# Two-slot buffer for the sigmoid steps in both Vector passes of the up projection

A Trainium2 kernel in raw Bass, reviewed for correctness before it was run.

## The reference

~~~python
import numpy as np
import jax
import jax.numpy as jnp
def _softmax(x, axis=-1):
    return jax.nn.softmax(x, axis=axis)
def _gelu(x):
    return jax.nn.gelu(x, approximate=True)
def _silu(x):
    return jax.nn.silu(x)
def _sigmoid(x):
    return jax.nn.sigmoid(x)
def _layernorm(x, axis=-1, eps=1e-05):
    m = jnp.mean(x, axis=axis, keepdims=True)
    v = jnp.var(x, axis=axis, keepdims=True)
    return (x - m) / jnp.sqrt(v + eps)
def _scatter_add(tgt, idx, src, axis=0):
    return tgt.at[idx].add(src)
def _segment_sum(src, seg, n):
    return jax.ops.segment_sum(src, seg, n)
kernel_name = 'mk_xattn_ffn_d1_seqx_r2_a51e40'
def setup_inputs(seed: int=0):
    np.random.seed(seed)
    _w = jnp.asarray
    def _rec_inputs():
        import jax
        import jax.numpy as jnp
        _rk = jax.random.key(seed)
        x = 7.22e-05 + 1 * jax.random.normal(jax.random.fold_in(_rk, 1), (16, 256, 512), jnp.float32)
        _lenS = 256 - jax.random.randint(jax.random.fold_in(_rk, 7), (16,), 0, max(1, 256 // 4) + 1, jnp.int32)
        _lenS2 = 256 - jax.random.randint(jax.random.fold_in(_rk, 8), (16,), 0, max(1, 256 // 4) + 1, jnp.int32)
        _ctx_1024P = jax.random.normal(jax.random.fold_in(_rk, 11), (16, 16, 512), jnp.float32)
        _ctx_1024c = jax.random.dirichlet(jax.random.fold_in(_rk, 511), 0.3 * jnp.ones((16,), jnp.float32), (16, 256))
        _ctx_1024t = jnp.einsum('bsk,bkd->bsd', _ctx_1024c, _ctx_1024P)
        _ctx_1024t = _ctx_1024t * jax.lax.rsqrt(jnp.mean(jnp.square(_ctx_1024t)) + 1e-12) * 0.953939
        ctx_1024 = 4.13588e-05 + 0.999923 * (_ctx_1024t + 0.3 * jax.random.normal(jax.random.fold_in(_rk, 611), (16, 256, 512), jnp.float32))
        return (x, ctx_1024)
    x, ctx_1024 = _rec_inputs()
    def _L0_xattn_setup():
        import jax, jax.numpy as jnp
        import numpy as np
        import math
        B, S, D, H = (4, 1024, 512, 16)
        HD = D // H
        def _rope_tables(seq_len, dim, base=10000.0):
            half = dim // 2
            inv_freq = 1.0 / base ** (jnp.arange(half, dtype=jnp.float32) / half)
            angles = jnp.arange(seq_len, dtype=jnp.float32)[:, None] * inv_freq[None, :]
            return (jnp.cos(angles), jnp.sin(angles))
        def _apply_rope(x, cos, sin):
            half = x.shape[-1] // 2
            x1, x2 = (x[..., :half], x[..., half:])
            c = cos[None, None, :, :]
            s = sin[None, None, :, :]
            return jnp.concatenate([x1 * c - x2 * s, x1 * s + x2 * c], axis=-1)
        key = jax.random.key(seed)
        ks = jax.random.split(key, 7)
        sc = 1.0 / math.sqrt(D)
        return {'Q': jax.random.normal(ks[0], (B, S, D), jnp.float32), 'K': jax.random.normal(ks[1], (B, S, D), jnp.float32), 'V': jax.random.normal(ks[2], (B, S, D), jnp.float32), 'Wq': jax.random.normal(ks[3], (D, D), jnp.float32) * sc, 'bq': jnp.zeros((D,), jnp.float32), 'Wk': jax.random.normal(ks[4], (D, D), jnp.float32) * sc, 'bk': jnp.zeros((D,), jnp.float32), 'Wv': jax.random.normal(ks[5], (D, D), jnp.float32) * sc, 'bv': jnp.zeros((D,), jnp.float32), 'Wo': jax.random.normal(ks[6], (D, D), jnp.float32) * sc, 'bo': jnp.zeros((D,), jnp.float32)}
    _L0_xattn_all = _L0_xattn_setup()
    _L0_xattn_in = {k: v for k, v in _L0_xattn_all.items() if k in ('Wq', 'bq', 'Wk', 'bk', 'Wv', 'bv', 'Wo', 'bo')}
    del _L0_xattn_all
    def _L0_ffn_setup():
        import jax, jax.numpy as jnp
        import numpy as np
        BLOCK = 32
        W_BITS = 4
        ACT_BITS = 16
        def act_qdq(x):
            qmax = 2.0 ** (ACT_BITS - 1) - 1.0
            scale = jnp.maximum(jnp.max(jnp.abs(x)) / qmax, 1e-12)
            return jnp.clip(jnp.round(x / scale), -qmax - 1.0, qmax) * scale
        def fixed_qdq_u16(x):
            scale = 1.0 / 65536.0
            return jnp.clip(jnp.round(x / scale), 0.0, 65535.0) * scale
        def lpbq_dequant(w):
            O, I = w.shape
            qmax = 2.0 ** (W_BITS - 1) - 1.0
            wb = w.reshape(O, I // BLOCK, BLOCK)
            s = jnp.maximum(jnp.max(jnp.abs(wb), axis=-1, keepdims=True) / qmax, 1e-12)
            wq = jnp.clip(jnp.round(wb / s), -qmax - 1.0, qmax) * s
            return wq.reshape(O, I)
        key = jax.random.key(seed)
        k1, k2, k3, k4 = jax.random.split(key, 4)
        B, S, H, I = (2, 2048, 512, 1536)
        x = jax.random.normal(k1, (B, S, H), jnp.float32)
        w_gate = jax.random.normal(k2, (I, H), jnp.float32) * 0.02
        w_up = jax.random.normal(k3, (I, H), jnp.float32) * 0.02
        w_down = jax.random.normal(k4, (H, I), jnp.float32) * 0.02
        return {'x': x, 'w_gate': w_gate, 'w_up': w_up, 'w_down': w_down}
    _L0_ffn_all = _L0_ffn_setup()
    _L0_ffn_in = {k: v for k, v in _L0_ffn_all.items() if k in ('w_gate', 'w_up', 'w_down')}
    del _L0_ffn_all
    return {'x': x, 'ctx_1024': ctx_1024, 'L0_xattn_Wq': _L0_xattn_in['Wq'], 'L0_xattn_bq': _L0_xattn_in['bq'], 'L0_xattn_Wk': _L0_xattn_in['Wk'], 'L0_xattn_bk': _L0_xattn_in['bk'], 'L0_xattn_Wv': _L0_xattn_in['Wv'], 'L0_xattn_bv': _L0_xattn_in['bv'], 'L0_xattn_Wo': _L0_xattn_in['Wo'], 'L0_xattn_bo': _L0_xattn_in['bo'], 'L0_ffn_w_gate': _L0_ffn_in['w_gate'], 'L0_ffn_w_up': _L0_ffn_in['w_up'], 'L0_ffn_w_down': _L0_ffn_in['w_down']}
def reference(x, ctx_1024, L0_xattn_Wq, L0_xattn_bq, L0_xattn_Wk, L0_xattn_bk, L0_xattn_Wv, L0_xattn_bv, L0_xattn_Wo, L0_xattn_bo, L0_ffn_w_gate, L0_ffn_w_up, L0_ffn_w_down):
    import jax
    import jax.numpy as jnp
    def _L0_xattn_ref(Q, K, V, Wq, bq, Wk, bk, Wv, bv, Wo, bo):
        import jax, jax.numpy as jnp
        import numpy as np
        import math
        B, S, D, H = (4, 1024, 512, 16)
        HD = D // H
        def _rope_tables(seq_len, dim, base=10000.0):
            half = dim // 2
            inv_freq = 1.0 / base ** (jnp.arange(half, dtype=jnp.float32) / half)
            angles = jnp.arange(seq_len, dtype=jnp.float32)[:, None] * inv_freq[None, :]
            return (jnp.cos(angles), jnp.sin(angles))
        def _apply_rope(x, cos, sin):
            half = x.shape[-1] // 2
            x1, x2 = (x[..., :half], x[..., half:])
            c = cos[None, None, :, :]
            s = sin[None, None, :, :]
            return jnp.concatenate([x1 * c - x2 * s, x1 * s + x2 * c], axis=-1)
        bs, n, _ = Q.shape
        q = (Q @ Wq.T + bq).reshape(bs, n, H, HD).transpose(0, 2, 1, 3)
        k = (K @ Wk.T + bk).reshape(bs, n, H, HD).transpose(0, 2, 1, 3)
        v = (V @ Wv.T + bv).reshape(bs, n, H, HD).transpose(0, 2, 1, 3)
        cos, sin = _rope_tables(n, HD)
        q = _apply_rope(q, cos, sin)
        k = _apply_rope(k, cos, sin)
        scores = jnp.einsum('bhqd,bhkd->bhqk', q, k) / math.sqrt(HD)
        causal = jnp.tril(jnp.ones((n, n), dtype=bool))
        scores = jnp.where(causal[None, None], scores, -jnp.inf)
        probs = jax.nn.softmax(scores, axis=-1)
        out = jnp.einsum('bhqk,bhkd->bhqd', probs, v)
        out = out.transpose(0, 2, 1, 3).reshape(bs, n, D)
        return out @ Wo.T + bo
    def _L0_ffn_ref(x, w_gate, w_up, w_down):
        import jax, jax.numpy as jnp
        import numpy as np
        BLOCK = 32
        W_BITS = 4
        ACT_BITS = 16
        def act_qdq(x):
            qmax = 2.0 ** (ACT_BITS - 1) - 1.0
            scale = jnp.maximum(jnp.max(jnp.abs(x)) / qmax, 1e-12)
            return jnp.clip(jnp.round(x / scale), -qmax - 1.0, qmax) * scale
        def fixed_qdq_u16(x):
            scale = 1.0 / 65536.0
            return jnp.clip(jnp.round(x / scale), 0.0, 65535.0) * scale
        def lpbq_dequant(w):
            O, I = w.shape
            qmax = 2.0 ** (W_BITS - 1) - 1.0
            wb = w.reshape(O, I // BLOCK, BLOCK)
            s = jnp.maximum(jnp.max(jnp.abs(wb), axis=-1, keepdims=True) / qmax, 1e-12)
            wq = jnp.clip(jnp.round(wb / s), -qmax - 1.0, qmax) * s
            return wq.reshape(O, I)
        x = act_qdq(x)
        up = act_qdq(x @ lpbq_dequant(w_up).T)
        gate = act_qdq(x @ lpbq_dequant(w_gate).T)
        sig = fixed_qdq_u16(jax.nn.sigmoid(gate))
        gate = act_qdq(gate * sig)
        o = act_qdq(gate * up)
        return o @ lpbq_dequant(w_down).T
    x = x + _L0_xattn_ref(_layernorm(x, axis=-1), ctx_1024, ctx_1024, L0_xattn_Wq, L0_xattn_bq, L0_xattn_Wk, L0_xattn_bk, L0_xattn_Wv, L0_xattn_bv, L0_xattn_Wo, L0_xattn_bo)
    x = x + _L0_ffn_ref(_layernorm(x, axis=-1), L0_ffn_w_gate, L0_ffn_w_up, L0_ffn_w_down)
    return x
_drawn_inputs = setup_inputs
def setup_inputs(seed=0):
    import zlib
    import numpy as np
    out = dict(_drawn_inputs(seed))
    spreads = {'L0_xattn_bq': (0.0, 0.433),
     'L0_xattn_bk': (0.0, 0.8),
     'L0_xattn_bv': (0.0, 0.1),
     'L0_xattn_bo': (0.0, 0.1)}
    factors = {}
    for name, (base, spread) in spreads.items():
        noise = np.random.default_rng([zlib.crc32(name.encode()), seed]).standard_normal(out[name].shape)
        drawn = base * np.exp(spread * noise) if base else spread * noise
        out[name] = jnp.asarray(drawn.astype(out[name].dtype))
    for name, factor in factors.items():
        out[name] = (out[name] * factor).astype(out[name].dtype)
    return out
~~~

## The kernel before

This version failed with a data race:

~~~text
RaceCondition: Single-core race (core 0)
WRITE(up_sig_steps) without proper synchronization with prior op READ(up_sig_steps) which is DVE instruction #1535, but this WRITE is only synchronized with DVE instructions through #1534.
Prior Instruction I-9124 : DVE TENSOR_TENSOR_REDUCE_MULT_MAX out=[dt.float32@up_chain_set:[[4096, 128], [1, 1024]], dt.float32@up_act_peaks_set:[[16, 128], [1, 1]]] in=[dt.int16@up_size_set:[[2048, 128], [1, 1024]], dt.uint16@up_sig_steps_set:[[1024, 128], [1, 1024]], 0, 1] isa_opcode=174 verify=True op_name=TENSOR_TENSOR_REDUCE_MULT_MAX rd1_en=True subdim=0 shape=CustomDveShape.TTSS imm2=0.0 row=1 perf_max=0 stateful=False 
Current Instruction I-9128 : DVE TensorScalarPtr wait:S[up_sig_ready]>=R[DVE_tmp_9125] out=[dt.uint16@up_sig_steps_set:[[1024, 128], [1, 1024]]] in=[dt.float32@up_chain_set+1024:[[4096, 128], [1, 1024]], 65536, 65535] op0=AluOpType.mult reverse0=False op1=AluOpType.min reverse1=False apply_transpose=False is_tensor_scalar_addr=False is_scalar_tensor_tensor=False is_tensor_tensor_scan=False negate_second_output=False  update:S[up_dve_step]++1
~~~

Parts that the change does not touch are left out, as marked.

~~~python
from contextlib import ExitStack, contextmanager
import concourse.bass as bass
from concourse import mybir
ALU = mybir.AluOpType
ACT = mybir.ActivationFunctionType
AX = mybir.AxisListType
F32 = mybir.dt.float32
F16 = mybir.dt.float16
BF16 = mybir.dt.bfloat16
I32 = mybir.dt.int32
I16 = mybir.dt.int16
U16 = mybir.dt.uint16
REDUCE = bass.bass_isa.ReduceOp
P = 128
BATCH, SEQ, D = 16, 256, 512
HEADS, HD = 16, 32
INNER = 1536
DC = D // P
TT = SEQ // P
IC = INNER // P
HG = P // HD
GROUPS = HEADS // HG
QBLOCK = 32
LN_EPS = 1e-5
STEP_FLOOR = 1e-12
TINY = 1e-30
EXPONENT = 0x7F800000
MAGIC = 1.5 * 2.0 ** 23
SCORE_SCALE = float(HD) ** -0.5
MASKED = -1e30
WMAX = 7.0
QMAX = 32767.0
SIG = 65536.0
HALF_TURN = [(k + HD // 2) % HD for k in range(HD)]
MATS = ("q", "k", "v", "o", "gate", "up", "down", "ctx")
MQ, MK, MV, MO, MG, MU, MD, MC = range(8)
# ... lines 37 to 76 left out
def prepare(nc, io, keep):
    CH, RB = 4, 4
    n_ffn, n_ctx = 3 * IC // CH, BATCH * TT // CH
    n_peak = 4 + n_ffn + n_ctx
    with ExitStack() as ctx:
        def buf(name, shape, dt):
            return ctx.enter_context(nc.sbuf_tensor(name, shape, dt))
        def sem(name):
            return ctx.enter_context(nc.semaphore(name))
# ... lines 86 to 97 left out
        banks = ctx.enter_context(nc.psum_tensor("prep_banks", [P, 4, D], F32))
        bias_bank = ctx.enter_context(nc.psum_tensor("bias_bank", [P, D], F32))
# ... lines 100 to 223 left out
        def _(act):
            act.wait_ge(scales_ready, 1)
            for u in range(4 * DC):
# ... lines 227 to 231 left out
                act.activation(keep["attn_hi"][:, m, :, r * P:(r + 1) * P], src, ACT.Copy,
                               scale=keep["inv"][:, m:m + 1]).then_inc(hi_ready, 1)
def turn_steps(i_in, nxt, nxt2, prev, weights=False):
    steps = []
# ... lines 236 to 273 left out
UNITS = 3
BODY = IC // UNITS
# ... lines 276 to 288 left out
def attend(nc, io, keep):
    RING = 4
    FILLS = 4 * GROUPS + TT + 2 * TT + TT + GROUPS + TT + UNITS
    with ExitStack() as ctx:
        def buf(name, shape, dt):
            return ctx.enter_context(nc.sbuf_tensor(name, shape, dt))
        def sem(name):
            return ctx.enter_context(nc.semaphore(name))
# ... lines 297 to 337 left out
        score_banks = ctx.enter_context(nc.psum_tensor("score_banks", [P, HG, D], F32))
        banks = ctx.enter_context(nc.psum_tensor("ring_banks", [P, RING, D], F32))
# ... lines 340 to 441 left out
        def _(dve):
# ... lines 443 to 478 left out
            def turn(i, steps, par):
# ... lines 480 to 486 left out
                for s, g in steps:
# ... lines 488 to 494 left out
                    if s == "quantise":
# ... lines 496 to 502 left out
                        link(dve.tensor_tensor(q, w, per_step[:, :].unsqueeze(2).to_broadcast([P, D // QBLOCK, QBLOCK]),
                                               ALU.mult))
                        link(dve.tensor_scalar(q, q, MAGIC, MAGIC + WMAX, ALU.add, ALU.min))
                        link(dve.tensor_scalar(st, st, inv_now[:, :], None, ALU.mult))
                        dve.tensor_scalar(q, q, MAGIC - WMAX - 1.0, MAGIC, ALU.max, ALU.subtract).then_inc(w_rounded, 1)
# ... lines 508 to 593 left out
        def _(act):
# ... lines 595 to 601 left out
            def exps(i, g):
                act.wait_ge(max_ready, i * GROUPS + (g + 1))
                for h in range(HG):
                    for part, (lo, hi) in enumerate(((0, P), (P, 3 * P))):
                        last = act.activation(prob[:, g % 2, h, lo:hi], score_banks[:, h, lo:hi], ACT.Exp,
                                              bias=neg_max[:, part, h:h + 1], scale=SCORE_SCALE,
                                              accum_out=row_sum[:, g % 2, part, h:h + 1])
                last.then_inc(exped, 1)
            def turn(i, steps, par):
                pending = None
                for s, g in steps:
# ... lines 613 to 615 left out
                    if s == "turn":
                        for k in range(2 * TT):
# ... lines 618 to 623 left out
                            else:
                                act.activation(ct[:, 0, :, t * P:(t + 1) * P], src, ACT.Copy,
                                               scale=keep["inv"][:, MC:MC + 1]).then_inc(turn_hi, 1)
                    if s == "value":
                        for t in range(TT):
# ... lines 629 to 637 left out
                    if s == "query_key":
# ... lines 639 to 641 left out
                        act.activation(raw[:, g % 2, 0, :], banks[:, b, 0:SEQ], ACT.Identity,
                                       bias=keep["bqk"][:, g:g + 1], scale=keep["back"][:, 0:1])
                        act.activation(raw[:, g % 2, 1, :], banks[:, b, SEQ:2 * SEQ], ACT.Identity,
                                       bias=keep["bqk"][:, DC + g:DC + g + 1],
                                       scale=keep["back"][:, 1:2]).then_inc(emptied[b], 1)
                    if s == "scores":
                        pending = (i, g)
# ... lines 649 to 744 left out
                            f = slice(h * HD, (h + 1) * HD)
                            pe.matmul(score_banks[:, h, P:3 * P], qk[f, g, 0, P:2 * P], qk[f, g, 1, :],
                                      start=False, stop=False)
                        for h in range(HG):
                            last = pe.matmul(score_banks[:, h, :].rearrange("p (a c) -> p a c", c=2 * P)[:, :, 0:P],
                                             keep["ident_b"][:, :], keep["mask"][:, :], start=False, stop=True)
                        last.then_inc(scored, 1)
                    if s == "turn_p":
                        ib = i - 1 if g == GROUPS - 1 else i
                        pe.wait_ge(normed, ib * GROUPS + (g + 1))
                        outs = []
                        for half in range(2):
                            b, n = fill()
                            for h in range(2):
                                for q in range(TT):
                                    last = pe.transpose(banks[:, b, h * SEQ + q * P:h * SEQ + (q + 1) * P],
                                                        prob[:, g % 2, 2 * half + h, q * P:(q + 1) * P], ident[:, :])
                            last.then_inc(filled[b], 1)
                            outs.append((b, n + 1))
                        b, n = fill()
                        for h in range(HG):
                            last = pe.transpose(banks[:, b, h * P:(h + 1) * P], prob[:, g % 2, h, 2 * P:3 * P], ident[:, :])
                        last.then_inc(filled[b], 1)
                        outs.append((b, n + 1))
                    if s == "apply":
                        vp = v[:, 1 - par if g == GROUPS - 1 else par]
                        b, n = fill()
                        for k, n_out in outs:
                            pe.wait_ge(emptied[k], n_out)
                        for h in range(HG):
                            cols = slice((g * HG + h) * HD, (g * HG + h + 1) * HD)
                            pe.matmul(banks[h * HD:(h + 1) * HD, b, 0:SEQ], vp[:, 0, cols], pt0[:, h, :],
                                      start=True, stop=False)
                        for h in range(HG):
                            cols = slice((g * HG + h) * HD, (g * HG + h + 1) * HD)
                            last = pe.matmul(banks[h * HD:(h + 1) * HD, b, P:SEQ], vp[:, 1, cols], pt1[:, h, :],
                                             start=False, stop=True)
                        last.then_inc(filled[b], 1)
                        heads_out = (b, n + 1)
                    if s == "out":
                        pe.wait_ge(emptied[heads_out[0]], heads_out[1])
                        for t in range(TT):
                            b, n = fill()
                            tile = slice(t * P, (t + 1) * P)
                            three(banks[:, b, :], [((ot[:, 0, c, tile], ot[:, 1, c, tile]),
                                                    (attn_hi[:, MO, c, :], attn_lo[:, MO, c, :]))
                                                   for c in range(DC)]).then_inc(filled[b], 1)
                    if s == "turn_x2":
                        pe.wait_ge(xn2_ready, i)
                        for t in range(TT):
                            b, n = fill()
                            for c in range(DC):
                                last = pe.transpose(banks[:, b, c * P:(c + 1) * P], xn2[:, t, c * P:(c + 1) * P], ident[:, :])
                            last.then_inc(filled[b], 1)
            turns(pe, turn, [(f, FILLS, RING) for f in ring.fills])
N = 512
TOK = BATCH * SEQ
NG = TOK // N
W2 = 2 * N
PIECES = TOK // W2
def hold(eng, sem, value, held):
    eng.wait_ge(sem, value)
    eng.sem_inc(held, 1)
class Scales:
    names = ("top", "x_step", "x_per", "g_step", "g_per", "a_step", "a_per", "a_unit", "a_fold",
             "u_step", "u_per", "o_step", "o_per", "o_unit", "o_fold", "g_back", "u_back", "d_back")
    def __init__(self, tile):
        self.tile = tile
    def __getitem__(self, name):
        k = self.names.index(name)
        return self.tile[:, k:k + 1]
def quantum(dve, link, sc, what, unit=None):
    if unit is not None:
        link(dve.tensor_tensor(sc["top"], sc["top"], unit, ALU.mult))
    link(dve.tensor_scalar(sc[what + "_step"], sc["top"], 1.0 / QMAX, STEP_FLOOR, ALU.mult, ALU.max))
    link(dve.reciprocal(sc[what + "_per"], sc[what + "_step"]))
def project(nc, io, keep, sc, xq, qg, phase):
    up = phase == "up"
    turns_of_2 = IC // 2
    with ExitStack() as ctx:
        def buf(name, shape, dt):
            return ctx.enter_context(nc.sbuf_tensor(f"{phase}_{name}", shape, dt))
        def sem(name):
            return ctx.enter_context(nc.semaphore(f"{phase}_{name}"))
        ST, CB = 2, 4
        w = buf("w", [P, 2, 2, DC, P], F16)
        stage = buf("stage", [P, ST, W2], F32)
        peaks = buf("peaks", [P, 2 * PIECES], F32)
        if up:
            chain = buf("chain", [P, CB, W2], F32)
            sig_steps = buf("sig_steps", [P, W2], U16)
            size = buf("size", [P, CB // 2, W2], I16)
            act_peaks = buf("act_peaks", [P, 4 * PIECES], F32)
        else:
            xt_in = buf("xt_in", [P, 2, DC, N], F32)
            x_steps = buf("x_steps", [P, DC, N], I16)
        banks = ctx.enter_context(nc.psum_tensor(f"{phase}_banks", [P, 4, 2, N], F32))
        w_in = [sem(f"w_in{b}") for b in range(2)]
        xt_loaded = [sem(f"xt_loaded{b}") for b in range(2)]
        xq_ready = sem("xq_ready")
        filled, staged, peaked = sem("filled"), sem("staged"), sem("peaked")
        stored = [sem(f"stored{b}") for b in range(ST)]
        joined, top_ready, scales_ready = sem("joined"), sem("top_ready"), sem("scales_ready")
        joined2, top2_ready, scales2_ready = sem("joined2"), sem("top2_ready"), sem("scales2_ready")
        chain_in = [sem(f"chain_in{b}") for b in range(CB)]
        steps_ready, sig_ready, act_done, act_steps = sem("steps_ready"), sem("sig_ready"), sem("act_done"), sem("act_steps")
        dve_step, held_act, held_dve = sem("dve_step"), sem("held_act"), sem("held_dve")
        block = ctx.enter_context(nc.Block())
        dst = (io["ups"] if up else io["gates"]).rearrange("m p (j c) -> m p j c", c=W2)
        gates = io["gates"].rearrange("(k a) p (j c) -> k p a j c", c=W2, a=4)
        w_units = io["w_parts"][IC:2 * IC] if up else io["w_parts"][0:IC]
        run_peak = keep["run_peak"]
        act_run = keep["act_peak"]
        @block.sync
        def _(sp):
            for b in range(2):
                sp.dma_start(w[:, b], w_units[b]).then_inc(w_in[b], 16)
            if not up:
                for n in range(NG):
                    if n >= 2:
                        sp.wait_ge(xq_ready, n - 1)
                    for j in range(N // SEQ):
                        sp.dma_start(xt_in[:, n % 2, :, j * SEQ:(j + 1) * SEQ],
                                     io["xt2"][n * (N // SEQ) + j]).then_inc(xt_loaded[n % 2], 16)
            piece, used = Tally(), [Tally(), Tally()]
            fills = Tally()
            def store_all(i):
                for a in range(2):
                    for j in range(PIECES):
                        sp.wait_ge(staged, piece.next())
                        sp.dma_start(row(dst, i * 2 + a)[:, j, :], stage[:, j % ST, :]).then_inc(stored[j % ST], 16)
            def weights(i, b):
                sp.wait_ge(filled, fills.value)
                sp.dma_start(w[:, b], row(w_units, i * 2 + (2 + b))).then_inc(w_in[b], 16)
            acts = Tally()
            n_chain = 4 * PIECES
            def turn(i, second, more, chain_first):
                c = 0
                for a in range(2):
                    for j in range(PIECES):
                        if up and not second:
                            for _ in range(2):
                                if chain_first and c < CB:
                                    pass
                                else:
                                    sp.wait_ge(act_done, acts.next())
                                q, r = divmod(c, PIECES)
                                g = row(gates, i)[:, q, r, :]
                                sp.dma_start(chain[:, c % CB, :], g).then_inc(chain_in[c % CB], 16)
                                c += 1
                        sp.wait_ge(staged, piece.next())
                        sp.dma_start(row(dst, i * 2 + a)[:, j, :], stage[:, j % ST, :]).then_inc(stored[j % ST], 16)
                    fills.value = fills.value + PIECES
                    fills.made += 1
                    if more:
                        weights(i, a)
            third = turns_of_2 // 2
            if up:
                turn(0, False, True, True)
                with loop(sp, 1, third, [(piece, 2 * PIECES), (acts, n_chain)]) as i:
                    fills.value = i * (2 * PIECES)
                    turn(i, False, True, False)
                with loop(sp, third, turns_of_2 - 1, [(piece, 2 * PIECES)]) as i:
                    fills.value = i * (2 * PIECES)
                    turn(i, True, True, False)
            else:
                with loop(sp, 0, turns_of_2 - 1, [(piece, 2 * PIECES)]) as i:
                    fills.value = i * (2 * PIECES)
                    turn(i, True, True, False)
            turn(turns_of_2 - 1, True, False, False)
            for b in range(ST):
                sp.wait_ge(stored[b], 16 * (IC * PIECES // ST + 1))
        @block.tensor
        def _(pe):
            weights_in = [Tally(by=16), Tally(by=16)]
            emptied = Tally(-4)
            def turn(i, first):
                for a in range(2):
                    pe.wait_ge(w_in[a], weights_in[a].next())
                    for j in range(PIECES):
                        if first and a == 0:
# ... lines 926 to 945 left out
        def _(act):
# ... lines 947 to 953 left out
            def evacuate(j):
# ... lines 955 to 957 left out
                act.activation(stage[:, j % ST, :], banks[:, j].rearrange("p h n -> p (h n)"), ACT.Copy,
                               scale=back).then_inc(staged, 1)
            per_turn = [(fills, 2 * PIECES), (free, 2 * PIECES)] + [(t, 2 * PIECES // ST) for t in store]
            if not up:
# ... lines 962 to 967 left out
            steps, sigs, acts = Tally(), Tally(), Tally()
            def piece_of(k, c):
                q, r = divmod(c, PIECES)
                start = k * (4 * TOK) + (q * TOK + r * W2)
                return qg[:, bass.ds(start, W2)]
            third = turns_of_2 // 2
            n_chain = 4 * PIECES
            with loop(act, 0, third, per_turn + [(t, n_chain // CB) for t in loads] + [(steps, n_chain)]) as i:
                c = 0
                for a in range(2):
                    for j in range(PIECES):
                        evacuate(j)
                        for _ in range(2):
                            b = c % CB
                            hold(act, chain_in[b], loads[b].next(), held_act)
                            if c % 2 == 0:
                                act.activation(size[:, c % CB // 2, :], chain[:, b, :], ACT.Abs, scale=sc["g_per"])
                            act.activation(piece_of(i, c), chain[:, b, :], ACT.Copy, scale=sc["g_per"]).then_inc(steps_ready, 1)
                            hold(act, steps_ready, steps.next(), held_act)
                            act.activation(chain[:, b, :], piece_of(i, c), ACT.Sigmoid,
                                           scale=sc["g_step"]).then_inc(sig_ready, 1)
                            c += 1
            act.wait_ge(scales2_ready, 1)
            act.sem_inc(act_steps, 1)
            last_act = [None]
            done2 = Tally(IC * PIECES)
            def steps_of(k, c):
                hold(act, act_done, done2.next(), held_act)
                act.activation(piece_of(k, c), chain[:, c % CB, :], ACT.Copy, scale=sc["a_fold"]).then_inc(act_steps, 1)
            with loop(act, 0, third, per_turn + [(done2, n_chain)]) as i:
                c = 0
                for a in range(2):
                    for j in range(PIECES):
                        evacuate(j)
                        for _ in range(2):
                            act.activation(chain[:, c % CB, :], piece_of(i, c), ACT.Sigmoid,
                                           scale=sc["g_step"]).then_inc(sig_ready, 1)
                            if c > 0:
                                steps_of(i, c - 1)
                            c += 1
                steps_of(i, c - 1)
        @block.gpsimd
        def _(pool):
            pool.wait_ge(joined, 1)
            pool.partition_all_reduce(sc["top"], run_peak[:, 0:1], P, REDUCE.max).then_inc(top_ready, 1)
            if up:
                pool.wait_ge(joined2, 1)
                pool.partition_all_reduce(sc["top"], act_run[:, 0:1], P, REDUCE.max).then_inc(top2_ready, 1)
        @block.vector
        def _(dve):
            done = Tally()
            def link(ins):
                ins.then_inc(dve_step, 1)
                dve.wait_ge(dve_step, done.next())
            pieces = Tally()
            if not up:
                dve.tensor_copy(run_peak[:, 0:1], keep["x2_peak"][:, :]).then_inc(joined, 1)
                dve.wait_ge(top_ready, 1)
                quantum(dve, link, sc, "x")
                link(dve.tensor_tensor(sc["g_back"], sc["x_step"], keep["half"][:, MG:MG + 1], ALU.mult))
                link(dve.memset(run_peak[:, :], 0.0))
                dve.tensor_tensor(sc["u_back"], sc["x_step"], keep["half"][:, MU:MU + 1], ALU.mult).then_inc(scales_ready, 1)
                for n in range(NG):
                    dve.wait_ge(xt_loaded[n % 2], 16 * (N // SEQ) * (n // 2 + 1))
                    if n > 0:
                        dve.wait_ge(xq_ready, n)
                    link(dve.tensor_scalar(x_steps[:, :, :], xt_in[:, n % 2], sc["x_per"], None, ALU.mult))
                    link(dve.tensor_copy(xq[:, 0, n], x_steps[:, :, :]))
                    dve.tensor_tensor(xq[:, 1, n], x_steps[:, :, :], xq[:, 0, n], ALU.subtract).then_inc(xq_ready, 1)
            else:
                link(dve.tensor_reduce(run_peak[:, 0:1], run_peak[:, :], AX.X, ALU.max))
                link(dve.memset(act_run[:, :], 0.0))
                dve.tensor_copy(act_run[:, 0:1], act_run[:, 0:1]).then_inc(joined, 1)
                dve.wait_ge(top_ready, 1)
                link(dve.memset(run_peak[:, :], 0.0))
                quantum(dve, link, sc, "g")
                dve.tensor_scalar(sc["a_unit"], sc["g_step"], 1.0 / SIG, None, ALU.mult).then_inc(scales_ready, 1)
                dve.wait_ge(scales_ready, 1)
            def peak_of(a, j):
                dve.wait_ge(staged, pieces.next())
                dve.tensor_reduce(peaks[:, a * PIECES + j:a * PIECES + j + 1], stage[:, j % ST, :], AX.X, ALU.max,
                                  apply_absolute_value=True).then_inc(peaked, 1)
            all_peaks = Tally(ST)
            def join():
                for _ in range(2 * PIECES):
                    all_peaks.next()
                dve.wait_ge(peaked, all_peaks.value)
                link(dve.tensor_tensor(run_peak[:, :], run_peak[:, :], peaks[:, :], ALU.max))
            per_turn = [(pieces, 2 * PIECES), (all_peaks, 2 * PIECES)]
            if not up:
                with loop(dve, 0, turns_of_2, per_turn + [(done, 1)]):
                    for a in range(2):
                        for j in range(PIECES):
                            peak_of(a, j)
                    join()
                return
            sigs, acts, freed = Tally(), Tally(), Tally()
            def piece_of(k, c):
                q, r = divmod(c, PIECES)
                return qg[:, bass.ds(k * (4 * TOK) + (q * TOK + r * W2), W2)]
            third = turns_of_2 // 2
            n_chain = 4 * PIECES
            with loop(dve, 0, third, per_turn + [(done, n_chain + n_chain // 2 + 2), (sigs, n_chain), (acts, n_chain)]) as i:
                c = 0
                for a in range(2):
                    for j in range(PIECES):
                        peak_of(a, j)
                        for _ in range(2):
                            b = c % CB
                            dve.wait_ge(sig_ready, sigs.next())
                            link(dve.tensor_scalar(sig_steps[:, :], chain[:, b, :], SIG, SIG - 1.0, ALU.mult, ALU.min))
                            if c % 2 == 0:
                                dve.sem_inc(held_dve, 1)
                                dve.tensor_tensor_reduce(out=chain[:, b, :], in0=size[:, c % CB // 2, :],
                                                         in1=sig_steps[:, :], scale=1.0, scalar=0.0, op0=ALU.mult,
                                                         op1=ALU.max, accum_out=act_peaks[:, c:c + 1]).then_inc(act_done, 1)
                            else:
                                link(dve.tensor_tensor(chain[:, b, :], piece_of(i, c), sig_steps[:, :], ALU.mult))
                                dve.tensor_reduce(act_peaks[:, c:c + 1], chain[:, b, :], AX.X, ALU.max,
                                                  apply_absolute_value=True).then_inc(act_done, 1)
                            acts.next()
                            c += 1
                dve.wait_ge(act_done, acts.value)
                link(dve.tensor_tensor(act_run[:, :], act_run[:, :], act_peaks[:, :], ALU.max))
                join()
            link(dve.tensor_reduce(act_run[:, 0:1], act_run[:, :], AX.X, ALU.max))
            dve.tensor_copy(act_run[:, 1:2], act_run[:, 0:1]).then_inc(joined2, 1)
            dve.wait_ge(top2_ready, 1)
            quantum(dve, link, sc, "a", unit=sc["a_unit"])
            dve.tensor_tensor(sc["a_fold"], sc["a_unit"], sc["a_per"], ALU.mult).then_inc(scales2_ready, 1)
            written = Tally(IC * PIECES)
            with loop(dve, 0, third, per_turn + [(done, n_chain + 1), (sigs, n_chain), (written, n_chain)]) as i:
                c = 0
                for a in range(2):
                    for j in range(PIECES):
                        peak_of(a, j)
                        for _ in range(2):
                            b = c % CB
                            dve.wait_ge(act_done, written.value)
                            dve.wait_ge(sig_ready, sigs.next())
                            link(dve.tensor_scalar(sig_steps[:, :], chain[:, b, :], SIG, SIG - 1.0, ALU.mult, ALU.min))
                            written.next()
                            dve.tensor_tensor(chain[:, b, :], piece_of(i, c), sig_steps[:, :],
                                              ALU.mult).then_inc(act_done, 1)
                            c += 1
                join()
def find_product_peak(nc, io, keep, sc, qg):
    CB = 4
    with ExitStack() as ctx:
        def buf(name, shape, dt):
            return ctx.enter_context(nc.sbuf_tensor("peak_" + name, shape, dt))
        def sem(name):
            return ctx.enter_context(nc.semaphore("peak_" + name))
        u = buf("u", [P, CB, W2], F32)
        u_steps = buf("u_steps", [P, PIECES, W2], I16)
        a_size = buf("a_size", [P, PIECES // 2, W2], I16)
        product = buf("product", [P, 2, W2], F32)
        peaks = buf("peaks", [P, PIECES], F32)
        u_in = [sem(f"u_in{b}") for b in range(CB)]
        joined, top_ready, scales_ready = sem("joined"), sem("top_ready"), sem("scales_ready")
        steps_ready, steps_used = sem("steps_ready"), sem("steps_used")
        joined2, top2_ready = sem("joined2"), sem("top2_ready")
        dve_step, held = sem("dve_step"), sem("held")
        block = ctx.enter_context(nc.Block())
        ups = io["ups"].rearrange("m p (j c) -> m p j c", c=W2)
        run_peak = keep["run_peak"]
        @block.sync
        def _(sp):
            sp.dma_start(keep["w_down"][:, :, :, :, :],
                         io["w_parts"][2 * IC:3 * IC].rearrange("u p a c o -> p u a c o")).then_inc(keep["w_down_in"], 16)
            used = Tally()
            for j in range(PIECES):
                sp.dma_start(u[:, j, :], ups[0][:, j, :]).then_inc(u_in[j], 16)
            with loop(sp, 1, IC, [(used, PIECES)]) as m:
                for j in range(PIECES):
                    sp.wait_ge(steps_ready, used.next())
                    sp.dma_start(u[:, j, :], row(ups, m)[:, j, :]).then_inc(u_in[j], 16)
            sp.wait_ge(keep["w_down_in"], 16)
        @block.scalar
        def _(act):
            act.sem_inc(steps_used, PIECES)
            act.wait_ge(scales_ready, 1)
            loads, free = [Tally(by=16) for _ in range(CB)], Tally()
            with loop(act, 0, IC, [(t, 1) for t in loads] + [(free, PIECES)]) as m:
                for j in range(PIECES):
                    act.wait_ge(u_in[j], loads[j].next())
                    act.wait_ge(steps_used, free.next())
                    if j % 2:
                        act.activation(u_steps[:, j, :], u[:, j, :], ACT.Copy, scale=sc["u_per"]).then_inc(steps_ready, 1)
                    else:
                        act.activation(u_steps[:, j, :], u[:, j, :], ACT.Abs, scale=sc["u_per"])
                        act.activation(a_size[:, j // 2, :], qg[:, bass.ds(m * TOK + j * W2, W2)], ACT.Abs).then_inc(steps_ready, 1)
        @block.gpsimd
        def _(pool):
            pool.wait_ge(joined, 1)
            pool.partition_all_reduce(sc["top"], run_peak[:, 0:1], P, REDUCE.max).then_inc(top_ready, 1)
            pool.wait_ge(joined2, 1)
            pool.partition_all_reduce(sc["top"], run_peak[:, 0:1], P, REDUCE.max).then_inc(top2_ready, 1)
        @block.vector
        def _(dve):
            done = Tally()
            def link(ins):
                ins.then_inc(dve_step, 1)
                dve.wait_ge(dve_step, done.next())
            link(dve.tensor_reduce(run_peak[:, 0:1], run_peak[:, :], AX.X, ALU.max))
            dve.tensor_copy(run_peak[:, 1:2], run_peak[:, 0:1]).then_inc(joined, 1)
            dve.wait_ge(top_ready, 1)
            link(dve.memset(run_peak[:, :], 0.0))
            quantum(dve, link, sc, "u")
            dve.tensor_tensor(sc["o_unit"], sc["a_step"], sc["u_step"], ALU.mult).then_inc(scales_ready, 1)
            ready = Tally()
            with loop(dve, 0, IC, [(done, PIECES // 2 + 1), (ready, PIECES)]) as m:
                for j in range(PIECES):
                    dve.wait_ge(steps_ready, ready.next())
                    dve.wait_ge(steps_used, ready.value + 2)
                    if j % 2 == 0:
                        dve.sem_inc(held, 1)
                    if j % 2:
                        link(dve.tensor_tensor(product[:, 1, :], qg[:, bass.ds(m * TOK + j * W2, W2)], u_steps[:, j, :],
                                               ALU.mult))
                        dve.tensor_reduce(peaks[:, j:j + 1], product[:, 1, :], AX.X, ALU.max,
                                          apply_absolute_value=True).then_inc(steps_used, 1)
                    else:
                        dve.tensor_tensor_reduce(out=product[:, 0, :], in0=a_size[:, j // 2, :], in1=u_steps[:, j, :], scale=1.0,
                                                 scalar=0.0, op0=ALU.mult, op1=ALU.max,
                                                 accum_out=peaks[:, j:j + 1]).then_inc(steps_used, 1)
                dve.wait_ge(steps_used, ready.value + PIECES)
                link(dve.tensor_tensor(run_peak[:, 0:PIECES], run_peak[:, 0:PIECES], peaks[:, :], ALU.max))
            link(dve.tensor_reduce(run_peak[:, 0:1], run_peak[:, 0:PIECES], AX.X, ALU.max))
            dve.tensor_copy(run_peak[:, 1:2], run_peak[:, 0:1]).then_inc(joined2, 1)
            dve.wait_ge(top2_ready, 1)
            quantum(dve, link, sc, "o", unit=sc["o_unit"])
            link(dve.tensor_tensor(sc["o_fold"], sc["o_unit"], sc["o_per"], ALU.mult))
            link(dve.tensor_tensor(sc["d_back"], sc["o_step"], keep["half"][:, MD:MD + 1], ALU.mult))
def project_down(nc, io, keep, sc, qg):
    PR = IC // 2
    UB = 3
    TG = N // P
    with ExitStack() as ctx:
        def buf(name, shape, dt):
            return ctx.enter_context(nc.sbuf_tensor("down_" + name, shape, dt))
        def sem(name):
            return ctx.enter_context(nc.semaphore("down_" + name))
# ... lines 1211 to 1216 left out
        banks = ctx.enter_context(nc.psum_tensor("down_banks", [P, TG, D], F32))
# ... lines 1218 to 1272 left out
        def _(act):
            loads = [Tally(by=16) for _ in range(UB)]
            free_u, made, free_o = Tally(-2), Tally(), Tally(-2)
            def u_of(q, first):
# ... lines 1277 to 1280 left out
                else:
                    act.wait_ge(multiplied, free_u.next())
                act.activation(u_steps[:, q % 2], u[:, b], ACT.Copy, scale=sc["u_per"]).then_inc(u_ready, 1)
            def o_of(q, first):
                act.wait_ge(multiplied, made.next())
                if first:
                    free_o.next()
                else:
                    act.wait_ge(split, free_o.next())
                act.activation(o_steps[:, q % 2], product[:, q % 2], ACT.Copy, scale=sc["o_fold"]).then_inc(o_ready, 1)
            def group(first):
                for q in range(PR):
# ... lines 1293 to 1374 left out
def feed_forward(nc, io, keep):
    with ExitStack() as ctx:
        def buf(name, shape, dt):
            return ctx.enter_context(nc.sbuf_tensor(name, shape, dt))
# ... lines 1379 to 1381 left out
        keep["w_down_in"] = ctx.enter_context(nc.semaphore("w_down_in"))
        qg = buf("qg", [P, IC * TOK], I16)
        with ExitStack() as wide:
            xq = wide.enter_context(nc.sbuf_tensor("xq", [P, 2, NG, DC, N], F16))
# ... lines 1386 to 1390 left out
def build(nc, io):
    def scratch(name, shape, dt):
        return nc.dram_tensor(name + "_dram", shape, dt, kind="Internal").ap()
# ... lines 1394 to 1398 left out
    with ExitStack() as ctx:
        keep = {
            "half": ctx.enter_context(nc.sbuf_tensor("half", [P, 8], F32)),
            "x2_peak": ctx.enter_context(nc.sbuf_tensor("x2_peak", [P, 1], F32)),
        }
        with ExitStack() as first:
            def buf(name, shape, dt):
                keep[name] = first.enter_context(nc.sbuf_tensor(name, shape, dt))
# ... lines 1407 to 1422 left out
def kernel(x, ctx_1024, L0_xattn_Wq, L0_xattn_bq, L0_xattn_Wk, L0_xattn_bk, L0_xattn_Wv, L0_xattn_bv,
# ... lines 1424 to 1433 left out
    arrays = {
# ... lines 1435 to 1443 left out
        "cos": np.tile(np.concatenate([cos, cos]), (heads, 1)),
        "sin": np.tile(np.concatenate([sin, -sin]), (heads, 1)),
# ... lines 1446 to 1448 left out
    io = {k: nc.dram_tensor(f"in_{k}", v.shape, F32, kind="ExternalInput").ap() for k, v in arrays.items()}
    io["out"] = nc.dram_tensor("out_y", (BATCH, SEQ, D), F32, kind="ExternalOutput").ap()
# ... lines 1451 to 1454 left out
~~~

## The change

While the up projection runs, the Vector engine turns each piece of sigmoid(gate) into 16-bit steps and multiplies those by the gate steps. It does this once to find the peak of the product and once to quantise it. The step buffer `sig_steps` now has two slots chosen by `c % 2`, so an odd piece's steps can be written while the fused multiply-and-max of the preceding even piece still reads its own slot. Every writer and reader in both passes uses the slot of its piece, and the fused instruction stays without a wait directly behind it.

~~~diff
--- before.py
+++ after.py
@@ -831,9 +831,9 @@
         stage = buf("stage", [P, ST, W2], F32)
         peaks = buf("peaks", [P, 2 * PIECES], F32)
         if up:
             chain = buf("chain", [P, CB, W2], F32)
-            sig_steps = buf("sig_steps", [P, W2], U16)
+            sig_steps = buf("sig_steps", [P, 2, W2], U16)
             size = buf("size", [P, CB // 2, W2], I16)
             act_peaks = buf("act_peaks", [P, 4 * PIECES], F32)
         else:
             xt_in = buf("xt_in", [P, 2, DC, N], F32)
@@ -1074,16 +1074,16 @@
                         peak_of(a, j)
                         for _ in range(2):
                             b = c % CB
                             dve.wait_ge(sig_ready, sigs.next())
-                            link(dve.tensor_scalar(sig_steps[:, :], chain[:, b, :], SIG, SIG - 1.0, ALU.mult, ALU.min))
+                            link(dve.tensor_scalar(sig_steps[:, c % 2, :], chain[:, b, :], SIG, SIG - 1.0, ALU.mult, ALU.min))
                             if c % 2 == 0:
                                 dve.sem_inc(held_dve, 1)
                                 dve.tensor_tensor_reduce(out=chain[:, b, :], in0=size[:, c % CB // 2, :],
-                                                         in1=sig_steps[:, :], scale=1.0, scalar=0.0, op0=ALU.mult,
+                                                         in1=sig_steps[:, c % 2, :], scale=1.0, scalar=0.0, op0=ALU.mult,
                                                          op1=ALU.max, accum_out=act_peaks[:, c:c + 1]).then_inc(act_done, 1)
                             else:
-                                link(dve.tensor_tensor(chain[:, b, :], piece_of(i, c), sig_steps[:, :], ALU.mult))
+                                link(dve.tensor_tensor(chain[:, b, :], piece_of(i, c), sig_steps[:, c % 2, :], ALU.mult))
                                 dve.tensor_reduce(act_peaks[:, c:c + 1], chain[:, b, :], AX.X, ALU.max,
                                                   apply_absolute_value=True).then_inc(act_done, 1)
                             acts.next()
                             c += 1
@@ -1104,11 +1104,11 @@
                         for _ in range(2):
                             b = c % CB
                             dve.wait_ge(act_done, written.value)
                             dve.wait_ge(sig_ready, sigs.next())
-                            link(dve.tensor_scalar(sig_steps[:, :], chain[:, b, :], SIG, SIG - 1.0, ALU.mult, ALU.min))
+                            link(dve.tensor_scalar(sig_steps[:, c % 2, :], chain[:, b, :], SIG, SIG - 1.0, ALU.mult, ALU.min))
                             written.next()
-                            dve.tensor_tensor(chain[:, b, :], piece_of(i, c), sig_steps[:, :],
+                            dve.tensor_tensor(chain[:, b, :], piece_of(i, c), sig_steps[:, c % 2, :],
                                               ALU.mult).then_inc(act_done, 1)
                             c += 1
                 join()
 def find_product_peak(nc, io, keep, sc, qg):
~~~

## The check

The check is the build for the chip, then a run in the instruction-level simulator with its race detector on. The run must end, and the outputs must be finite and agree with the reference within bounds. The ways it can end:

A. it passes
B. a data race: two accesses to the same memory (SBUF, PSUM or DRAM) that nothing orders, a PSUM bank conflict among them
C. a semaphore race: a wait that different increments can meet, or an increment or clear that is not ordered with a wait and can change what the wait sees
D. deadlock or hang: instructions wait on each other for ever, whether the build finds the cycle, the simulator stops, or the run times out
E. NaN or inf turns up in an output or on the way
F. wrong values: finite, but they differ from the reference by more than the check allows
G. a read of memory that was never written or still holds another tile's data, or an access out of bounds
H. the build refuses the kernel: no space, an operand or instruction that the hardware rules do not allow, or a check of the builder such as low-precision accumulation
I. the chip stops the program with an error

## The review, before the run

**`sig_steps`, first pass (the reported race).** For even c the order is TS(c) with `link`, then `tensor_tensor_reduce` (TTR), which only increments `act_done`. For odd c it is TS with `link`, TT with `link`, then a reduce.
- TS(1) now writes slot 1, which TTR(0) does not touch. The earlier reader of slot 1 is the previous odd TT, and that one is linked.
- TS(2) rewrites slot 0, last read by TTR(0). By then Vector has waited on `dve_step` for TS(1) and TT(1), both later in the same queue. The old report counts order as "through #1534", so a wait on a later Vector instruction covers TTR(0).
- Between trips, c=15's links and `dve.wait_ge(act_done, acts.value)` cover TTR(14).

The Trainium skill's "VectorE: DVE Perf Modes" says queue order alone does not make a same-engine read-after-write safe, and the old report refuses an unordered overwrite after a read, so waits like these or an explicit drain are needed. They are present.

**`sig_steps`, second pass.** `dve.wait_ge(act_done, written.value)` starts at 48 and waits for the previous TT before each TS. One slot was already safe here, and two are as well.

**`chain`.** TTR and TT overwrite `chain[:, b]` only after TS has read it through `link`. SP reloads global piece G after `act_done >= G-3`, which is the completion of piece G-4. Turn 0 takes 12 waits and turn 1 starts at 13, slot 0, so the count fits.

In the second pass ACT's sigmoid(c) reuses the slot read by `steps_of(c-4)`. ACT has already held on `act_done` for c-2. That increment follows sigmoid(c-2), which is later in ACT's queue than `steps_of(c-4)`. Safe.

**`size`.** Slot `c % CB // 2` is rewritten at c+4. ACT first holds on `chain_in` for c+4, whose DMA SP issued after TTR(c)'s `act_done`. TTR's read of `size` is covered by `sig_ready`, which ACT raises after writing it.

**`act_peaks`.** Sixteen distinct columns are all written in each trip. The join waits for all sixteen increments and is linked before the next trip writes.

**Counts.** First-pass links per trip are 16 TS + 8 odd TT + 2 joins = 26, matching `n_chain + n_chain // 2 + 2`. The second pass has 16 + 1 = 17, matching `n_chain + 1`. Three trips of 16 give `act_done` = 48, where `done2` and `written` start. The change touches no count.

**Code the failed run had not reached.** `find_product_peak` uses the same fused instruction. `steps_used` starts at 4, and item G waits for G+3, so item G-2 is complete and `product[:, G%2]` is free. ACT waits for G+1, so item G-4 is complete and its `u_steps` and `a_size` slots are free. Links per trip are 2 + 1 = 3, as declared. `peaks` is joined after `ready.value + PIECES`. Safe.

**Space.** The buffer grows by 2 KiB per partition. `qg` 96, `xq` 64, `w` 4, `stage` 8, `chain` 16, `sig_steps` 4 and `size` 4 make 196 KiB plus small tiles. The Trainium skill's "SBUF — State Buffer" gives about 208 KiB usable. The visible code implies 194 KiB built before.

**Shapes.** `sig_steps[:, c % 2, :]` is `[P, 1024]` with unit step, the same operand shape as before. No reference to the old 2-D form remains in either loop.

**Numerics.** `size` holds non-negative steps, so a max seeded with 0.0 gives the absolute peak on even pieces. Odd pieces use `apply_absolute_value=True`. Steps are multiplied in fp32, and the scale `a_unit` is applied afterwards. Nothing is read unwritten.

**Deadlock.** No new wait is added. Pass two starts on `scales2_ready`, through `joined2` and `top2_ready`, with no path back.

**Least trust.** The stretch after the reported race, which the earlier run never simulated: the rest of the up phase, `find_product_peak` and the mostly omitted `project_down`. The visible parts close, but the omitted ones cannot be checked.

A 0.76, B 0.10, C 0.02, D 0.02, E 0.01, F 0.05, G 0.01, H 0.02, I 0.01

Forecast: A.

## The result

The version passed the check.

## Why

**The reported pair.** The tool message names a write of `up_sig_steps` whose input is `up_chain_set+1024`, so it is the steps instruction for chain slot 1. The prior read is a fused multiply-and-max whose peak goes to column 0 of `act_peaks`, so it belongs to c = 0. In the first pass that instruction increments only `act_done`. The next piece's write waited on `sig_ready` and on the `link` of the steps instruction just before the read. That is why the write was ordered only "through #1534" while the read was #1535.

**What the change does to it.** The writer for c = 1 is now `sig_steps[:, c % 2, :]`, slot 1, and the fused read of c = 0 uses slot 0. The two accesses no longer share bytes, so no wait is needed between them.

**Reuse of slot 0.** The steps instruction for c = 2 overwrites what the fused instruction of c = 0 read. Between them stand two `link`ed Vector instructions, the odd steps and `link(dve.tensor_tensor(chain[:, b, :], piece_of(i, c), sig_steps[:, c % 2, :], ALU.mult))`. Both come later in the same queue, and the message counts Vector order as a prefix. A wait on either therefore covers the fused read.

**Reuse of slot 1.** Its only first-pass reader is that odd multiply, which is linked. At the end of a trip, `dve.wait_ge(act_done, acts.value)` also covers c = 14, the last fused read of slot 0 in the trip.

**Second pass.** `dve.wait_ge(act_done, written.value)` starts from 48, which is 3 trips of 16. It holds each steps write until the previous multiply has finished. By this wait a single slot would also be ordered there; that version was not run.

**Other buffers of the fused instruction.** SP refills a chain slot only after `sp.wait_ge(act_done, acts.next())`. The first such wait is for c = 4 and needs 1, which the fused instruction of c = 0 supplies. ACT rewrites a `size` slot only after `chain_in` of that refill.

**Counts.** They are unchanged: 16 + 8 + 2 = 26 links per first-pass trip, and 16 + 1 = 17 in the second.

**Slips that would have broken it (not run).**
- Choosing the slot by `c // 2 % 2` gives the order 0, 0, 1, 1. The write for c = 1 would then land again on the slot still being read for c = 0.
- Leaving slot 0 in the odd multiply would use the even piece's steps, so the peak and its scale could be wrong with no race at all.
- Dropping the `link` on the odd multiply, with the declared count lowered by 8 to match, would leave `sig_steps` covered by the next link, but the following `tensor_reduce` would read `chain` with nothing ordering it after the write.

**What the evidence decides.** The two runs differ only in this buffer and its indices, and the race is gone. The pass also shows that the later phases, which the failing run is not shown to have reached, raise no fault in the simulator.

**What it does not settle.** It does not show how much time the unlinked fused instruction saves, or how close the outputs are to the bounds.

## On a chip

The fused instruction appears in the tool message as a custom Vector operation (`isa_opcode=174`, `row=1`), and the simulator pass does not show that its program runs on a chip. The Trainium skill's page on DVE scalar operands, write accounting and state says a program that writes more or fewer elements than its destination pattern promises hangs the NEFF. Nothing shown says whether a chip rounds the float-to-integer writes of the steps as the simulator does.

## The review in hindsight

The forecast was right. The deciding step was to go past the repaired pair and ask who next overwrites slot 0: "By then Vector has waited on `dve_step` for TS(1) and TT(1), both later in the same queue." It took the rule that a later wait covers earlier Vector instructions from the tool message's own wording, which is better ground than queue order alone.

Following the same fused instruction into `find_product_peak` was also sound. A sibling of the old race could have stood there, and the numbers closed it: `steps_used` starts at 4, and item G waits for G+3.

The space sum does not count `keep["w_down"]`, whose allocation is not visible. The argument that the smaller version had already built, with 2 KiB added, carried more weight than the total, and the build accepted the new size. The review found nothing wrong that was not there, and 0.10 on a further race was fair given how much code the failing run may not have reached.

## What to carry to other kernels

When an instruction deliberately has no wait directly behind it, list every buffer it reads and writes and find the next writer of each one, and the next reader of each one it writes. A second slot moves the overwrite one piece later: check that the slot index alternates at the same rate as the pieces, and that some wait on that instruction, or for a Vector instruction on a later compute instruction in the same queue (not a `sem_inc`), or an explicit drain, stands before the slot comes round again. After a race report, check the rest of the kernel for the same instruction, because that report alone says nothing about the code behind it.
